# A change to a kernel

A Trainium2 kernel in raw Bass. Each change is traced through the code before it is run; then its result is given, and at the end why.

## The inputs

From the reference program:

~~~python
kernel_name = 'mk_seq_postln_d2_jaxref_r4_7f6b8a'
~~~

The reference program's inputs, by name, type and shape:

~~~text
L0_attn_x: float32 [2, 1024, 512]
L0_attn_wq: float32 [512, 512]
L0_attn_wk: float32 [512, 512]
L0_attn_wv: float32 [512, 512]
L0_attn_wo: float32 [512, 512]
L0_attn_lambda_q1: float32 [16]
L0_attn_lambda_k1: float32 [16]
L0_attn_lambda_q2: float32 [16]
L0_attn_lambda_k2: float32 [16]
L0_attn_subln_w: float32 [32]
L0_ffn_gate_w: int32 [2048, 512]
L0_ffn_gate_scale: float32 [2048]
L0_ffn_up_w: int32 [2048, 512]
L0_ffn_up_scale: float32 [2048]
L0_ffn_down_w: int32 [512, 2048]
L0_ffn_down_scale: float32 [512]
L1_attn_Wq: float32 [512, 512]
L1_attn_Wk: float32 [128, 512]
L1_attn_Wv: float32 [128, 512]
L1_attn_Wo: float32 [512, 512]
L1_attn_lambda_q1: float32 [16]
L1_attn_lambda_k1: float32 [16]
L1_attn_lambda_q2: float32 [16]
L1_attn_lambda_k2: float32 [16]
L1_attn_ln_w: float32 [32]
L1_ffn_weight: float32 [512, 512]
L1_ffn_scale_weight: float32 [512]
L1_ffn_bias: float32 [512]
~~~

## The kernel

This version passes the check below. Parts that the changes do not touch are left out, as marked.

~~~python
import math
from contextlib import ExitStack
import concourse.bass as bass
from concourse import mybir
F32 = mybir.dt.float32
BF16 = mybir.dt.bfloat16
I32 = mybir.dt.int32
F32R = mybir.dt.float32r
ALU = mybir.AluOpType
ACT = mybir.ActivationFunctionType
AX = mybir.AxisListType
ds = bass.ds
P = 128
B, T, D = 2, 1024, 512
TOK = B * T
KD = D // P
CH = 512
NCH = TOK // CH
NT = TOK // P
HD = 16
VD = 2 * HD
NH = D // VD
KV_HEADS = 4
PARTS = 2
# ... lines 25 to 28 left out
SROWS = len(Q_PART) * HD
FROWS = SROWS + 2
HALF = P // 2
STACK_LOADS = 2 * (len(Q_PART) + len(K_PART))
KT = T // P
QC = T // CH
QPC = CH // P
HEADS = B * NH
SBUF_ALIGN = 32
GT = 2
GROUPS = FT // GT
GROUP_BUFFERS = 2
H_SIZE = GROUP_BUFFERS * GT * CH
WRITTEN_OUT = 6
GW = KD * GT * P
EPS = 1e-5
LAMBDA_INIT = 0.8 - 0.6 * math.exp(-0.3 * 12)
# ... lines 46 to 56 stand in the diff
class Layer:
    def __init__(self, name, k_dims, v_dims, causal, pattern, first_pairs, copied_after):
        self.name, self.k_dims, self.v_dims, self.causal = name, k_dims, v_dims, causal
        self.k_heads = 2 if k_dims == D else 1
        self.q_tiles, self.k_tiles = D // P, k_dims // P
        self.units = NCH * (self.q_tiles + self.k_tiles)
        tiles = list(range(self.q_tiles + self.k_tiles))
        early = [0, self.q_tiles] + [m for m in tiles if m not in (0, self.q_tiles)]
        self.tile = [(c, m) for c in range(NCH) for m in (early if c else tiles)]
        self.steps = [(qc, kt, max(0, kt - QPC * qc) * P if causal else 0)
                      for qc in range(QC) for kt in range(QPC * (qc + 1) if causal else KT)]
        self.pairs = []
        for qt in range(KT):
            keys = (qt + 1) * P if causal else T
            for kc in range(-(-keys // CH)):
                self.pairs.append((qt, kc, min(CH, keys - kc * CH), causal and kc == qt // QPC))
        self.masking = [u for u, x in enumerate(self.pairs) if x[3]]
        self.qc_last = [max(s for s, x in enumerate(self.steps) if x[0] == qc) for qc in range(QC)]
        self.pattern, self.first_pairs, self.copied_after = pattern, first_pairs, copied_after
        self.items = self.projections() + self.heads()
        later = [x[1] for x in self.items[self.items.index(("shift", 0)):] if x[0] == "unit"]
        self.shift_store = later[1] if len(later) > 1 else None
        self.filled_at, self.bank_at = {}, {}
        bank = fills = 0
        for item in self.items:
            if item[0] == "pair":
                self.bank_at["maxima", *item[1:], 0], self.bank_at["maxima", *item[1:], 1] = bank, bank + 1
                fills += 1
                self.filled_at["maxima", *item[1:], 0] = self.filled_at["maxima", *item[1:], 1] = fills
                bank += 2
            elif item[0] in ("maxima", "shift", "turn"):
                fills += 1
                self.bank_at[item], self.filled_at[item] = bank, fills
                bank += 1
    def projections(self):
        MT = self.q_tiles + self.k_tiles
# ... lines 93 to 100 stand in the diff
            out.append(item)
            if shift_at == i:
                out.append(("shift", 0))
            while i >= start and at * (len(work) - start) < self.first_pairs * (i + 1 - start):
                out.append(("pair", *divmod(at, len(self.pairs))))
                at += 1
                if at == len(self.pairs):
                    shift_at = i + 1
        return out
    def heads(self):
        S, U = len(self.steps), len(self.pairs)
        done = {"score": [SUM_LAG] * 2, "maxima": [self.first_pairs] * 2, "sum": 0, "shift": 1}
        out, turns = [("score", *divmod(i, S), sub) for i in range(SUM_LAG) for sub in range(2)], []
        def take(name, size, sub):
            at = done[name][sub]
            done[name][sub] += 1
            if at < HEADS * size:
                out.append((name, *divmod(at, size), sub))
        for _ in range(HEADS):
            for what in self.pattern:
                if what in "SUV":
                    for _ in range(2 if what == "S" else 1):
                        take("score", S, 0 if done["score"][0] == done["score"][1] else 1)
                elif what in "PQR":
                    for sub in {"P": (0, 1), "Q": (0,), "R": (1,)}[what]:
                        take("maxima", U, sub)
                elif what == "X" and done["shift"] < HEADS:
                    out.append(("shift", done["shift"]))
                    done["shift"] += 1
                elif what == "T" and turns:
                    out.append(("turn", *turns.pop(0)))
                elif what == "W":
                    n, s = divmod(done["sum"], S)
                    out.append(("sum", n, s))
                    done["sum"] += 1
                    if s in self.qc_last:
                        turns.append((n, self.qc_last.index(s)))
        return out + [("turn", *t) for t in turns]
    def masked_before(self, n, u):
        at = self.masking.index(u)
        return (n, self.masking[at - 1]) if at else (n - 1, self.masking[-1])
    def v_column(self, n):
        tile = (n // NH) * KT
        col = (n % NH) * VD if self.v_dims == D else ((n % NH) // (NH // KV_HEADS)) * VD
# ... lines 145 to 154 stand in the diff
        self.offset = -(-nc.sbuf_base // SBUF_ALIGN) * SBUF_ALIGN
        self.whole = ctx.enter_context(nc.sbuf_tensor(name, [P, size], F32))
    def taken_by(self, user, shape, dtype, at=0):
        return self.nc.alloc_sbuf_tensor_at(f"{self.name}_{user}", shape, dtype, offset=self.offset + 4 * at)
class Split:
    def __init__(self, hi, lo):
        self.hi, self.lo = hi, lo
    def __getitem__(self, at):
        return Split(self.hi[at], self.lo[at])
def product(pe, out, terms, start=True, stop=True):
    passes = [x for lhs, rhs in terms for x in ((lhs.hi, rhs.hi), (lhs.hi, rhs.lo), (lhs.lo, rhs.hi))]
    for i, (lhs, rhs) in enumerate(passes):
        last = pe.matmul(out, lhs, rhs, start=start and i == 0, stop=stop and i == len(passes) - 1)
    return last
def wait_from_first(engine, semaphore, count):
    if not isinstance(count, int) or count > 0:
        engine.wait_ge(semaphore, count)
def attention_phase(nc, L, xT, q_parts_d, k_parts_d, v_sb, attn_area, w_first, neg_lambda, C, early_q, early_k, loads, w_d=None,
                    x_stage=None, xT_d=None):
    S, U, KH, MT = len(L.steps), len(L.pairs), L.k_heads, L.q_tiles + L.k_tiles
    PAIRS = HEADS // 2
    widths = [D, L.k_dims, L.v_dims]
    first_load = xT_d is not None
    attn = attn_area.whole
    with ExitStack() as ctx:
        sb = lambda n, s, d: ctx.enter_context(nc.sbuf_tensor(f"{L.name}_{n}", s, d))
        ps = lambda n, s, d: ctx.enter_context(nc.psum_tensor(f"{L.name}_{n}", s, d))
        sem = lambda n: ctx.enter_context(nc.semaphore(f"{L.name}_{n}"))
        w_at = [KD * sum(widths[:i]) for i in range(3)]
        staged = [attn_area.whole[:, w_first + at:w_first + at + KD * x].rearrange("p (k n) -> p k n", k=KD)
                  for at, x in zip(w_at, widths)]
        w_area = Area(ctx, nc, f"{L.name}_w_hi", max(KD * sum(widths), PRING * 2 * CH + CH + 2 * QPC * VD))
        w = [Split(w_area.taken_by(f"w{n}", [P, KD, x], F32R, at),
                   attn_area.taken_by(f"{L.name}_w{n}_lo", [P, KD, x], F32R, w_first + at))
             for n, at, x in zip("qkv", w_at, widths)]
        part = [[sb(f"part{r}{i}", [P, CH], F32R) for i in range(PARTS)] for r in range(PART_BUFFERS)]
        q = [early_q] + [xT.hi[:, 2 * (i % 2):2 * (i % 2) + 2, (i // 2) * T:(i // 2 + 1) * T] for i in range(PAIR_RING)]
        k = [early_k] + [xT.lo[:, 2 * (i % 2):2 * (i % 2) + KH, (i // 2) * T:(i // 2 + 1) * T] for i in range(PAIR_RING)]
        prob = [w_area.taken_by(f"prob{i}", [P, 2, CH], F32, i * 2 * CH) for i in range(PRING)]
        sums = w_area.taken_by("sums", [P, CH], F32, PRING * 2 * CH)
        half = w_area.taken_by("half", [P, QPC, 2, VD], F32, PRING * 2 * CH + CH)
        ones_rows = attn_area.taken_by(f"{L.name}_ones_rows", [2, T], F32R, NT * D - T)
        ones = sb("ones", [P, VD], F32)
        maxima = sb("maxima", [P, 2, 2 * KT, 2], F32)
        shift = sb("shift", [P, 2 * KT], F32)
        shift_rows = [sb(f"shift_rows{i}", [2 * KT, P], F32R) for i in range(2)]
        if L.causal:
# ... lines 202 to 209 stand in the diff
            w_in, x_in = [None, sem("w_in1"), sem("w_in2")], [None] + [sem(f"x_in{c}") for c in range(1, NCH)]
            pool_hi, pool_lo = sem("pool_hi"), sem("pool_lo")
        split_hi, split_lo = sem("split_hi"), sem("split_lo")
        qk_done, v_done, v_kept = sem("qk_done"), sem("v_done"), sem("v_kept")
        part_hi, part_lo = sem("part_hi"), sem("part_lo")
        stored = [sem(f"stored{r}") for r in range(PART_BUFFERS)]
        q_in = [sem(f"q_in{i}") for i in range(PAIR_RING + 1)]
        shift_in = sem("shift_in")
        ready = sem("ready")
        scored, exped, masked, summed, out_copied = (sem("scored"), sem("exped"), sem("masked"), sem("summed"),
                                                     sem("out_copied"))
        filled, freed = sem("filled"), sem("freed")
        shift_made, shift_copied = sem("shift_made"), sem("shift_copied")
        out_recip, out_kept = sem("out_recip"), sem("out_kept")
        loaded = sem("loaded")
        block = ctx.enter_context(nc.Block())
        jobs = [(staged[0][:, i, :], w[0][:, i, :], None) for i in range(KD)]
        if first_load:
            jobs += [(x_stage[:, i, 0:CH], xT[:, i, 0:CH], None) for i in range(KD)]
# ... lines 229 to 231 left out
        def slot(p):
            return 1 + (p - 1) % PAIR_RING if p else 0
# ... lines 234 to 236 left out
        def diagonal(s):
            qc, kt, _ = L.steps[s]
            return L.causal and kt >= QPC * qc
        def selected(n, s):
            return n * sum(diagonal(i) for i in range(S)) + sum(diagonal(i) for i in range(s + 1))
        @block.sync
        def _(sp):
            def load(p):
                i = slot(p)
# ... lines 246 to 248 left out
                elif p > PAIR_RING:
                    sp.wait_ge(scored, (p - PAIR_RING + 1) * 4 * S)
                else:
                    wait_stored(QC * MT)
                    sp.wait_ge(v_done, NT // B * ((i - 1) // 2 + 1))
                for sub in range(2):
                    for at in range(len(Q_PART)):
                        rows = slice(HALF * sub + at * HD, HALF * sub + (at + 1) * HD)
                        kept = slice(Q_PART[at] * HD, (Q_PART[at] + 1) * HD)
                        first = 4 * p + sub
                        sp.dma_start(q[i][rows, :, :].bitcast(F32), q_parts_d[first:first + 3:2, kept, :].rearrange("s r t -> r s t")
# ... lines 260 to 262 left out
                        sp.dma_start(k[i][rows, :, :].bitcast(F32), k_parts_d[heads, kept, :].rearrange("s r t -> r s t")
                                     ).then_inc(q_in[i], 16)
                    if p <= PAIR_RING:
                        for h in range(KH):
                            sp.dma_start(k[i][HALF * sub + SROWS:HALF * sub + FROWS, h, :].bitcast(F32),
                                         ones_rows[:, :].bitcast(F32)).then_inc(q_in[i], 16)
            def shift_row(n):
                sp.wait_ge(shift_copied, 2 * (n + 1))
                for sub in range(2):
                    for i in range(2):
                        row = HALF * sub + SROWS + i
                        sp.dma_start(q[slot(n // 2)][row:row + 1, n % 2, :].bitcast(F32),
                                     shift_rows[i][sub * KT:(sub + 1) * KT, :].bitcast(F32)).then_inc(shift_in, 16)
            def load_w(i):
                sp.dma_start(staged[i], w_d[i].rearrange("(k p) n -> p k n", p=P)).then_inc(w_in[i], 16)
            def load_x(c):
                cols = slice(c * CH, (c + 1) * CH)
                sp.dma_start(x_stage[:, :, cols], xT_d.rearrange("(k p) n -> p k n", p=P)[:, :, cols]
                             ).then_inc(x_in[c], 16)
            def store(u):
                c, m = L.tile[u]
                dst, mm, dims = (q_parts_d, m, D) if m < L.q_tiles else (k_parts_d, m - L.q_tiles, L.k_dims)
                first = (c // QC) * (dims // HD) + mm * (P // HD)
                sp.wait_ge(part_lo, u + 1)
                for i in range(PARTS):
                    sp.dma_start(dst[first:first + P // HD, i * HD:(i + 1) * HD, (c % QC) * CH:(c % QC + 1) * CH],
                                 part[u % PART_BUFFERS][i][:, :].bitcast(F32)).then_inc(stored[u % PART_BUFFERS], 16)
            def wait_stored(units):
                for r in range(PART_BUFFERS):
                    sp.wait_ge(stored[r], 16 * PARTS * len(range(r, units, PART_BUFFERS)))
# ... lines 293 to 297 left out
            for what, *at in L.items:
                if what == "unit":
# ... lines 300 to 304 left out
                elif what == "values" and at[0] in (NT // B - 1, NT // B + QPC - 1):
                    load(1 + at[0] // (NT // B))
                elif what == "score":
# ... lines 308 to 310 left out
            wait_stored(L.units)
            load(3)
            load(4)
            for n in range(1, HEADS):
# ... lines 315 to 317 left out
            sp.wait_ge(shift_in, 64 * HEADS)
        @block.gpsimd
        def _(pool):
            pool.memset(ones_rows[:, :].bitcast(F32), 1.0).then_inc(ready, 1)
            if L.causal:
                pool.memset(mask[:, :], 0.0).then_inc(mask_made, 1)
                pool.wait_ge(mask_made, 1)
                pool.affine_select(out=mask[:, CH - P:CH], in_=mask[:, CH - P:CH], compare_op=ALU.is_ge, fill=MASKED,
                                   base=0, pattern=[[-1, P]], channel_multiplier=1).then_inc(mask_made, 1)
            if first_load:
                for c in range(1, NCH):
                    pool.wait_ge(x_in[c], 16)
                    for i in range(KD):
                        at = (slice(None), i, slice(c * CH, (c + 1) * CH))
                        pool.tensor_copy(xT.hi[at], x_stage[at]).then_inc(pool_hi, 1)
                        pool.wait_ge(pool_hi, (c - 1) * KD + i + 1)
                        pool.tensor_tensor(xT.lo[at], x_stage[at], xT.hi[at], ALU.subtract).then_inc(pool_lo, 1)
            for n in range(HEADS):
                for s in range(S):
# ... lines 337 to 343 stand in the diff
                    pool.wait_ge(summed, 2 * S)
                    for dst, src in loads:
                        pool.dma_start(dst, src).then_inc(loaded, 16)
            pool.wait_ge(loaded, 16 * len(loads))
        @block.tensor
        def _(pe):
            def take_bank(item):
                if L.bank_at[item] >= RING:
                    pe.wait_ge(freed, L.bank_at[item] - RING + 1)
            def pair(n, u, subs=(0, 1)):
                qt, kc, keys, _ = L.pairs[u]
                i = slot(n // 2)
                if u == 0:
                    pe.wait_ge(q_in[i], pair_loaded(n // 2))
                for sub in subs:
                    take_bank(("maxima", n, u, max(subs)))
                    rows = slice(HALF * sub, HALF * sub + SROWS)
                    filling = pe.matmul(p_ring[:, L.bank_at["maxima", n, u, sub] % RING, 0:keys],
                                        q[i][rows, n % 2, qt * P:(qt + 1) * P],
                                        k[i][rows, L.k_head(n), kc * CH:kc * CH + keys], start=True, stop=True)
                filling.then_inc(filled, 1)
            def turn_shift(n):
                pe.wait_ge(shift_made, n + 1)
                take_bank(("shift", n))
                pe.matmul(p_ring[0:2 * KT, L.bank_at["shift", n] % RING, 0:P], shift[:, :], C.ident[:, :], start=True,
# ... lines 369 to 383 stand in the diff
                step = n * S + s
                first, final = kt == 0, s == L.qc_last[qc]
                if step == 0:
                    pe.wait_ge(v_kept, NT)
                if first and n + qc:
                    pe.wait_ge(out_copied, QC * n + qc)
# ... lines 390 to 396 stand in the diff
                    for i, lhs in enumerate((v, ones[:, :])):
                        r0 = (2 * sub + i) * VD
                        summing = pe.matmul(p_out[r0:r0 + VD, off:CH], lhs, prob[step % PRING][:, sub, off:CH],
                                            start=first, stop=final)
                summing.then_inc(summed, 1)
            def turn(n, qc):
                pe.wait_ge(out_copied, QC * n + qc + 1)
                take_bank(("turn", n, qc))
                for i in range(QPC):
# ... lines 406 to 417 stand in the diff
                    pe.wait_ge(split_lo, qk_jobs)
                if first_load and c and m == 0:
# ... lines 420 to 435 stand in the diff
                if what == "unit":
                    unit(*at)
                elif what == "values":
                    values(*at)
                elif what == "pair":
                    pair(*at)
                elif what == "maxima":
                    pair(*at[:2], at[2:])
                elif what == "score":
                    score(*at)
                elif what == "sum":
                    sum_up(*at)
                elif what == "turn":
                    turn(*at)
                else:
                    turn_shift(*at)
        @block.scalar
        def _(act):
            def copy_out(n, qc):
                act.wait_ge(summed, n * S + L.qc_last[qc] + 1)
                if n + qc:
# ... lines 457 to 470 stand in the diff
                    act.wait_ge(came, 16)
                act.activation(to.hi, src, ACT.Copy).then_inc(split_hi, 1)
            for what, *at in L.items:
                if what == "unit":
                    u = at[0]
# ... lines 476 to 497 stand in the diff
                qt, kc, keys, masking = L.pairs[u]
                if u == 0 and n >= 2:
                    dve.wait_ge(shift_made, n - 1)
                for sub in subs:
                    dve.wait_ge(filled, L.filled_at["maxima", n, u, sub])
                    to = maxima[:, n % 2, sub * KT + qt, kc:kc + 1]
                    scores = p_ring[:, L.bank_at["maxima", n, u, sub] % RING, 0:keys]
                    if masking:
                        if (n, u, sub) == (0, L.masking[0], 0):
                            dve.wait_ge(mask_made, 2)
                        before = (n, u) > (0, L.masking[0]) and L.masked_before(n, u)
                        if before:
                            dve.wait_ge(freed, L.bank_at["maxima", before[0], before[1], sub] + 1)
                        dve.tensor_tensor_reduce(masked_scores[sub][:, 0:keys], scores, mask[:, CH - keys:CH], 1.0, MASKED,
# ... lines 512 to 514 left out
            def make_shift(n):
                dve.wait_ge(freed, max(L.bank_at["maxima", n, U - 1, sub] for sub in range(2)) + 1)
                if n:
                    dve.wait_ge(filled, L.filled_at["shift", n - 1])
                dve.tensor_reduce(shift[:, :], maxima[:, n % 2, :, :], AX.X, ALU.max, negate=True).then_inc(shift_made, 1)
            def copy_shift(n):
                turned = p_ring[0:2 * KT, L.bank_at["shift", n] % RING, 0:P]
                dve.wait_ge(filled, L.filled_at["shift", n])
# ... lines 523 to 530 left out
            def keep(n, qc):
                kept, bank = QC * n + qc, L.bank_at["turn", n, qc]
                dve.wait_ge(filled, L.filled_at["turn", n, qc])
                cols = p_ring[:, bank % RING, :].rearrange("p (b s w) -> p b s w", b=QPC, s=2)
                if kept:
                    dve.wait_ge(out_kept, kept)
                dve.reciprocal(recip[:, :, :, 0], cols[:, :, :, VD]).then_inc(out_recip, 1)
                dve.wait_ge(out_recip, kept + 1)
                dve.tensor_tensor(half[:, :, :, :], cols[:, :, :, 0:VD], recip[:, :, :, :].to_broadcast([P, QPC, 2, VD]),
                                  ALU.mult).then_inc(freed, 1)
                dve.wait_ge(freed, bank + 1)
                tiles = attn[:, :].rearrange("p (t c) -> p t c", c=D)
                tile = (n // NH) * KT + qc * QPC
                to = tiles[:, tile:tile + QPC, (n % NH) * VD:(n % NH + 1) * VD]
                dve.scalar_tensor_tensor(
                    out=to, in0=half[:, :, 1, :], scalar=neg_lambda, in1=half[:, :, 0, :],
                    op0=ALU.mult, op1=ALU.add).then_inc(out_kept, 1)
            dve.memset(ones[:, :], 1.0).then_inc(ready, 1)
            dve.memset(maxima[:, :, :, :], -3e38).then_inc(ready, 1)
            dve.wait_ge(ready, 3)
            for i, (src, to, _) in enumerate(jobs):
                dve.wait_ge(split_hi, i + 1)
                dve.tensor_tensor(to.lo, src, to.hi, ALU.subtract).then_inc(split_lo, 1)
            for what, *at in L.items:
# ... lines 555 to 561 stand in the diff
                    if at[1] == U - 1:
                        make_shift(at[0])
                elif what == "maxima":
                    reduce(*at[:2], at[2:])
                    if at[1] == U - 1 and L.bank_at[what, *at] > L.bank_at[what, *at[:2], 1 - at[2]]:
                        make_shift(at[0])
                elif what == "shift":
                    copy_shift(*at)
                elif what == "turn":
                    keep(*at)
def tile_pipeline(engine, *stages, written_out=WRITTEN_OUT):
    def step(i, par, live=lambda t: True):
        for lag, f in stages:
            if live(i - lag):
                f(i - lag, (par - lag) % 2)
    for i in range(written_out):
        step(i, i % 2, lambda t: t >= 0)
    if written_out < NT:
        with engine.Fori(0, (NT - written_out) // 2, 1) as j:
            for par in range(2):
                step(2 * j + (written_out + par), par)
    for i in range(NT, NT + max(lag for lag, _ in stages)):
        step(i, i % 2, lambda t: t < NT)
def mix_phase(nc, name, attn, wo_area, norm_w, x, xT, C, loads, convert=None):
    with ExitStack() as ctx:
        sb = lambda n, s, d: ctx.enter_context(nc.sbuf_tensor(f"{name}_{n}", s, d))
        ps = lambda n, s, d: ctx.enter_context(nc.psum_tensor(f"{name}_{n}", s, d))
        sem = lambda n: ctx.enter_context(nc.semaphore(f"{name}_{n}"))
        wo_stage = wo_area.whole[:, :].rearrange("p (k n) -> p k n", k=KD)
        wo = Split(sb("wo_hi", [P, KD, D], F32R), wo_area.taken_by(f"{name}_wo_lo", [P, KD, D], F32R))
        square = sb("square", [P, D], F32)
# ... lines 593 to 595 left out
        normed = [sb(f"normed{i}", [P, D], F32) for i in range(2)]
# ... lines 597 to 602 left out
        p_nT = ps("p_nT", [P, 2, KD, P], F32)
        p_o = ps("p_o", [P, 2, D], F32)
        p_yT = ps("p_yT", [P, 2, KD, P], F32)
# ... lines 606 to 613 left out
        block = ctx.enter_context(nc.Block())
# ... lines 615 to 623 left out
        def _(dve):
            def invert(t, par):
# ... lines 626 to 630 left out
                dve.tensor_tensor(normed[par][:, :].rearrange("p (h w) -> p h w", w=VD),
                                  attn[:, ds(t * D, D)].rearrange("p (h w) -> p h w", w=VD),
                                  inv_rms[:, :].unsqueeze(2).to_broadcast([P, NH, VD]), ALU.mult).then_inc(scaled, 1)
# ... lines 634 to 649 left out
            def mean_squares(t, par):
                dve.wait_ge(squared, t + 1)
                wait_from_first(dve, rooted, t)
                dve.tensor_reduce(mean_sq[:, :], square[:, :].rearrange("p (h w) -> p h w", w=VD), AX.X,
# ... lines 654 to 673 left out
        def _(act):
            def root(t, par):
                act.wait_ge(summed, t + 1)
                wait_from_first(act, inverted, t)
                act.activation(rms[:, :], mean_sq[:, :], ACT.Sqrt, bias=C.eps[:, 0:1], scale=1.0 / VD
                               ).then_inc(rooted, 1)
            def deviation(t, par):
                act.wait_ge(stat2, t + 1)
                wait_from_first(act, rstd_done, t)
                act.activation(std[:, :], mv[:, 1:2], ACT.Sqrt, bias=C.eps[:, 0:1]).then_inc(std_done, 1)
            def turned_value(t, par):
                act.wait_ge(turned, t + 1)
                wait_from_first(act, projected, t - 1)
                act.activation(normed_T[par].hi[:, :, :], p_nT[:, par, :, :], ACT.Copy).then_inc(turned_hi, 1)
            def squares(t, par):
                wait_from_first(act, summed, t)
                act.activation(square[:, :], attn[:, ds(t * D, D)], ACT.Square).then_inc(squared, 1)
# ... lines 691 to 694 left out
            def y_value(t, par):
                act.wait_ge(y_turned, t + 1)
                act.activation(xT.hi[:, :, ds(t * P, P)], p_yT[:, par, :, :], ACT.Copy).then_inc(y_hi, 1)
            for k in range(KD):
                act.wait_ge(wo_scaled, k + 1)
                act.activation(wo.hi[:, k, :], wo_stage[:, k, :], ACT.Copy).then_inc(wo_hi, 1)
# ... lines 701 to 703 left out
        def _(pe):
            def turn(t, par):
                pe.wait_ge(scaled, t + 1)
                wait_from_first(pe, turned_lo, t - 1)
                for i in range(KD):
                    last = pe.transpose(p_nT[:, par, i, :], normed[par][:, i * P:(i + 1) * P], C.ident[:, :])
                last.then_inc(turned, 1)
            def project(t, par):
                pe.wait_ge(turned_lo, t + 1)
                wait_from_first(pe, added, t - 1)
                product(pe, p_o[:, par, :], [(normed_T[par][:, i, :], wo[:, i, :]) for i in range(KD)]
                        ).then_inc(projected, 1)
            def turn_y(t, par):
                pe.wait_ge(y_done, t + 1)
                wait_from_first(pe, y_lo, t - 1)
                for i in range(KD):
                    last = pe.transpose(p_yT[:, par, i, :], x[:, t, i * P:(i + 1) * P], C.ident[:, :])
                last.then_inc(y_turned, 1)
            pe.wait_ge(wo_lo, KD)
            tile_pipeline(pe, (3, project), (5, turn_y), (1, turn), written_out=NT)
def convert_weights(pool, area, done=None):
    for i in range(3):
        piece = area.whole[:, i * GW:(i + 1) * GW]
        converted = pool.tensor_scalar(piece, piece.bitcast(I32), 1.0, -ZERO_POINT, ALU.mult, ALU.add)
        if done is not None:
            converted.then_inc(done, 1)
def ffn_group_loads(stage, weights, g):
    gate, up, down = weights
    cut = lambda i, **sizes: stage[:, i * GW:(i + 1) * GW].rearrange("p (k n) -> p k n", **sizes)
    return [(cut(0, k=KD), gate[:, :, ds(g * (GT * P), GT * P)]), (cut(1, k=KD), up[:, :, ds(g * (GT * P), GT * P)]),
            (cut(2, k=GT), down[:, ds(g * GT, GT), :])]
def ffn_phase(nc, weights, areas, d_scale, room, scales, x, xT, C, loads):
    name = "ffn"
    with ExitStack() as ctx:
        sb = lambda n, s, d: ctx.enter_context(nc.sbuf_tensor(f"{name}_{n}", s, d))
        ps = lambda n, s, d: ctx.enter_context(nc.psum_tensor(f"{name}_{n}", s, d))
        sem = lambda n: ctx.enter_context(nc.semaphore(f"{name}_{n}"))
        w = [Split(sb(f"w{i}_hi", [P, 3 * GW], F32R), area.taken_by("lo", [P, 3 * GW], F32R))
             for i, area in enumerate(areas)]
        stage = [area.whole[:, :].bitcast(I32) for area in areas]
        real = [area.whole[:, :] for area in areas]
        cut = lambda i, part, **sizes: Split(*(a[:, part * GW:(part + 1) * GW].rearrange("p (k n) -> p k n", **sizes)
                                               for a in (w[i].hi, w[i].lo)))
        wg, wu, wd = ([cut(i, part, k=k) for i in range(2)] for part, k in ((0, KD), (1, KD), (2, GT)))
        h_shape = [P, GROUP_BUFFERS, GT, CH]
        h = Split(room.taken_by("h_hi", h_shape, F32R), room.taken_by("h_lo", h_shape, F32R, H_SIZE))
        h_full = [sb(f"h{i}", [P, CH], F32) for i in range(2)]
        silu = [sb(f"silu{i}", [P, CH], F32) for i in range(2)]
# ... lines 752 to 755 left out
        p_g = ps("p_g", [P, 2, CH], F32)
        p_u = ps("p_u", [P, 2, CH], F32)
        p_d = ps("p_d", [P, QPC, D], F32)
# ... lines 759 to 766 left out
        block = ctx.enter_context(nc.Block())
# ... lines 768 to 794 left out
        def _(pe):
            def gate_up(n, c, par):
                for i in range(GT):
                    m = n * GT + i
                    at = slice(c * CH, (c + 1) * CH)
                    wait_from_first(pe, silu_done, m - 1)
                    product(pe, p_g[:, i % 2, :], [(wg[par][:, k, i * P:(i + 1) * P], xT[:, k, at]) for k in range(KD)]
                            ).then_inc(g_done, 1)
                    wait_from_first(pe, h_done, m - 1)
                    product(pe, p_u[:, i % 2, :], [(wu[par][:, k, i * P:(i + 1) * P], xT[:, k, at]) for k in range(KD)]
                            ).then_inc(u_done, 1)
            def down(n, c, par, banks):
                pe.wait_ge(h_lo, GT * n + GT)
                for t in range(QPC):
                    wait_from_first(pe, added, n * QPC + t + 1 - banks)
                    product(pe, p_d[:, t % banks, :],
                            [(h[:, c % 2, i, t * P:(t + 1) * P], wd[par][:, i, :]) for i in range(GT)]
                            ).then_inc(d_done, 1)
            def turn(c):
                for t in range(QPC):
# ... lines 815 to 817 left out
                    for i in range(KD):
                        last = pe.transpose(p_yT[:, t % 2, i, :], x[:, u, i * P:(i + 1) * P], C.ident[:, :])
                    last.then_inc(y_turned, 1)
            def group(g, par):
                pe.wait_ge(w_lo, 3 * g + 3)
                for c in range(NCH):
# ... lines 824 to 828 left out
                    if isinstance(g, int) and g and c >= 2:
                        turn(c - 2)
            over_groups(pe, group)
            down(GROUPS * NCH - 1, NCH - 1, 1, 2)
            turn(NCH - 2)
            turn(NCH - 1)
        @block.scalar
        def _(act):
            def gate_up(g, c, par):
                n = g * NCH + c
                for i in range(GT):
# ... lines 840 to 848 left out
                    act.activation(h.hi[:, c % 2, i, :], h_full[i % 2][:, :], ACT.Copy).then_inc(h_hi, 1)
            def prepare(g, par, i):
# ... lines 851 to 855 left out
                act.activation(w[par].hi[:, piece], real[par][:, piece], ACT.Copy).then_inc(w_hi, 1)
            def deviation(c):
                act.wait_ge(stat2, (c + 1) * QPC)
                wait_from_first(act, rstd_done, c)
                act.activation(std[:, :], mv[:, :, 1], ACT.Sqrt, bias=C.eps[:, 0:1]).then_inc(std_done, 1)
# ... lines 861 to 865 left out
            def y_value(c):
                for t in range(QPC):
                    u = c * QPC + t
                    act.wait_ge(y_turned, u + 1)
                    act.activation(xT.hi[:, :, u * P:(u + 1) * P], p_yT[:, t % 2, :, :], ACT.Copy).then_inc(y_hi, 1)
# ... lines 871 to 889 left out
        def _(dve):
# ... lines 891 to 935 left out
            def prepare(g, par, i):
# ... lines 937 to 940 left out
                if i == 2:
                    wait_from_first(dve, w_real, 3 * g)
                    for k in range(GT):
                        cols = slice(2 * GW + k * D, 2 * GW + (k + 1) * D)
# ... lines 945 to 968 left out
def linear_phase(nc, w_area, scale, bias, x, xT, out_d, C):
    name = "lin"
    BANKS = 4
    with ExitStack() as ctx:
        sb = lambda n, s, d: ctx.enter_context(nc.sbuf_tensor(f"{name}_{n}", s, d))
        ps = lambda n, s, d: ctx.enter_context(nc.psum_tensor(f"{name}_{n}", s, d))
        sem = lambda n: ctx.enter_context(nc.semaphore(f"{name}_{n}"))
        w_stage = w_area.whole[:, :].rearrange("p (k n) -> p k n", k=KD)
        w = Split(sb("w_hi", [P, KD, D], F32R), w_area.taken_by("lin_w_lo", [P, KD, D], F32R))
# ... lines 978 to 981 left out
        p_o = ps("p_o", [P, 2, D], F32)
# ... lines 983 to 987 left out
        block = ctx.enter_context(nc.Block())
        tile = lambda t: x[:, ds(t, 1), :].squeeze(1)
        @block.sync
        def _(sp):
            for t in range(NT):
                sp.wait_ge(y_done, t + 1)
                sp.dma_start(out_d[t * P:(t + 1) * P, :], x[:, t, :]).then_inc(stored, 16)
            sp.wait_ge(stored, 16 * NT)
        @block.gpsimd
        def _(pool):
            with pool.Fori(0, NT, 1) as t:
                pool.tensor_tensor(tile(t), tile(t), bias, ALU.add).then_inc(biased, 1)
        @block.tensor
        def _(pe):
            def project(t, par):
                wait_from_first(pe, added, t - 1)
                product(pe, p_o[:, par, :], [(xT[:, i, t * P:(t + 1) * P], w[:, i, :]) for i in range(KD)]
                        ).then_inc(o_done, 1)
            pe.wait_ge(w_lo, KD)
            tile_pipeline(pe, (0, project), written_out=NT)
        @block.scalar
        def _(act):
            def deviation(t, par):
                act.wait_ge(stat2, t + 1)
                wait_from_first(act, rstd_done, t)
                act.activation(std[:, :], mv[:, 1:2], ACT.Sqrt, bias=C.eps[:, 0:1]).then_inc(std_done, 1)
# ... lines 1014 to 1017 left out
            for k in range(KD):
                act.wait_ge(w_scaled, k + 1)
                act.activation(w.hi[:, k, :], w_stage[:, k, :], ACT.Copy).then_inc(w_hi, 1)
# ... lines 1021 to 1049 left out
def setup_phase(nc, C, lambdas, neg_lambda, norm_ws, norm_w, loads):
    with ExitStack() as ctx:
        sb = lambda n, s, d: ctx.enter_context(nc.sbuf_tensor(f"set_{n}", s, d))
        sem = lambda n: ctx.enter_context(nc.semaphore(f"set_{n}"))
# ... lines 1054 to 1059 left out
        block = ctx.enter_context(nc.Block())
        @block.sync
        def _(sp):
            for dst, src in loads:
                sp.dma_start(dst, src).then_inc(rest_in, 16)
            for l in range(2):
# ... lines 1066 to 1069 left out
                for i in range(P // VD):
                    sp.dma_start(norm_w[i * VD:(i + 1) * VD, l:l + 1], norm_ws[l].unsqueeze(1)).then_inc(rest_in, 16)
            sp.wait_ge(rest_in, 16 * (len(loads) + 2 * (P // VD)))
        @block.gpsimd
        def _(pool):
            pool.memset(C.ident[:, :], 0.0).then_inc(blank, 1)
            pool.memset(C.eps[:, :], EPS).then_inc(blank, 1)
            pool.wait_ge(blank, 2)
            pool.affine_select(out=C.ident[:, :], in_=C.ident[:, :], compare_op=ALU.not_equal, fill=1.0, base=0,
# ... lines 1079 to 1090 left out
        def _(act):
            act.wait_ge(products, 2)
            act.activation(lam[:, :, :], dots[:, :, :], ACT.Exp).then_inc(exps, 1)
def program(nc, A, out):
    dram = lambda n, s, d: nc.dram_tensor(n, s, d, kind="Internal").ap()
    q_parts = [dram(f"q_parts{l}", (B * D // HD, PARTS * HD, T), F32) for l in range(2)]
    k_parts = [dram(f"k_parts{l}", (B * L.k_dims // HD, PARTS * HD, T), F32) for l, L in enumerate((L0, L1))]
    x0 = A["L0_attn_x"].rearrange("b t d -> (b t) d")
    out = out.rearrange("b t d -> (b t) d")
    with ExitStack() as ctx:
        sb = lambda n, s, d: ctx.enter_context(nc.sbuf_tensor(n, s, d))
        C = Constants()
        C.ident = sb("ident", [P, P], F32)
        C.eps = sb("eps", [P, 1], F32)
# ... lines 1105 to 1107 left out
        x_area = Area(ctx, nc, "x", NT * D)
        x = x_area.whole
        x_tiles = x[:, :].rearrange("p (t c) -> p t c", c=D)
        xT_rooms = [Area(ctx, nc, f"xT{i}", KD * TOK) for i in range(2)]
        xT = Split(*(room.taken_by("all", [P, KD, TOK], F32R) for room in xT_rooms))
        attn_area = Area(ctx, nc, "attn", NT * D)
        attn = attn_area.whole
        wo_area = Area(ctx, nc, "wo", KD * D)
# ... lines 1116 to 1119 left out
        setup_phase(
            nc, C, [[A[f"L{l}_attn_lambda_{x}"] for x in ("q1", "k1", "q2", "k2")] for l in range(2)], neg_lambda,
            [A["L0_attn_subln_w"], A["L1_attn_ln_w"]], norm_w,
            [(attn[:, 0:KD * D].rearrange("p (k n) -> p k n", k=KD), by_k(qkv0_w[0])),
             (x_stage[:, :, 0:CH], by_k(A["x_T"])[:, :, 0:CH]),
             (scales[:, 0, :], A["L0_ffn_gate_scale_T"]), (scales[:, 1, :], A["L0_ffn_up_scale_T"])])
        with ExitStack() as layer:
            v_sb = layer.enter_context(nc.sbuf_tensor("v_all0", [P, NT * L0.v_dims], F32))
            attention_phase(nc, L0, xT, q_parts[0], k_parts[0], v_sb, attn_area, 0, neg_lambda[0][:, 0:1], C,
                            x_area.taken_by("early_q", [P, 2, TOK], F32R)[:, :, 0:T],
                            x_area.taken_by("early_k", [P, 2, TOK], F32R, 2 * TOK)[:, :, 0:T],
                            [(x_tiles, x0.rearrange("(t p) d -> p t d", p=P)), (wo_stage, by_k(A["L0_attn_wo_T"]))],
                            qkv0_w, x_stage, A["x_T"])
        with ExitStack() as layer:
            ffn_areas = [Area(layer, nc, f"ffn_w{i}", 3 * GW) for i in range(2)]
            d_scale = layer.enter_context(nc.sbuf_tensor("d_scale", [P, D], F32))
            w_gud = [by_k(A[f"L0_ffn_{w}_w_T"]) for w in ("gate", "up", "down")]
            loads = [(d_scale[:, :], A["L0_ffn_down_scale"].partition_broadcast(P))]
            mix_phase(nc, "mix0", attn, wo_area, norm_w[:, 0:1], x_tiles, xT, C,
                      loads + ffn_group_loads(ffn_areas[0].whole[:, :].bitcast(I32), w_gud, 0), ffn_areas[0])
            qkv1_loads, w_at = [], 2 * H_SIZE
            for w in ("Wq", "Wk", "Wv"):
                src = by_k(A[f"L1_attn_{w}_T"])
                width = KD * src.shape[2]
                qkv1_loads.append((attn[:, w_at:w_at + width].rearrange("p (k n) -> p k n", k=KD), src))
                w_at += width
            ffn_phase(nc, w_gud, ffn_areas, d_scale, attn_area, scales, x_tiles, xT, C, qkv1_loads)
        with ExitStack() as layer:
            v_sb = layer.enter_context(nc.sbuf_tensor("v_all1", [P, NT * L1.v_dims], F32))
# ... lines 1149 to 1151 left out
            attention_phase(nc, L1, xT, q_parts[1], k_parts[1], v_sb, attn_area, 2 * H_SIZE, neg_lambda[1][:, 0:1], C,
                            early_q[:, :, :], early_k[:, :, :], [(wo_stage, by_k(A["L1_attn_Wo_T"]))])
            early.close()
            lin_area = Area(layer, nc, "lin_w", KD * D)
            lin_rows = layer.enter_context(nc.sbuf_tensor("lin_rows", [P, 2, D], F32))
            mix_phase(nc, "mix1", attn, wo_area, norm_w[:, 1:2], x_tiles, xT, C,
# ... lines 1158 to 1160 left out
            linear_phase(nc, lin_area, lin_rows[:, 0, :], lin_rows[:, 1, :], x_tiles, xT, out, C)
# ... lines 1162 to 1167 left out
def kernel(**inputs):
# ... lines 1169 to 1181 left out
    out = nc.dram_tensor("out", (B, T, D), F32, kind="ExternalOutput").ap()
# ... lines 1183 to 1185 left out
~~~

## The check

Each version is built for the chip and then run in the instruction-level simulator with its race detector on. The run must end, and the outputs must be finite and agree with the reference within bounds. A version can fail by a data race, a semaphore race, a deadlock, NaN or inf, wrong values, a read of memory that it has not written, or a refusal by the build. The simulator fills memory that was never written with NaN and refuses most reads of bytes that still belong to an earlier tile.

## Change 1, to the kernel above

~~~diff
--- before.py
+++ after.py
@@ -46,11 +46,11 @@
 MASKED = -1e30
 ZERO_POINT = 128.0
 PRING = 4
-RING = 4
-SCORE_BANKS = 3
-WORK_BANKS = 4
+RING = 3
 PAIR_RING = 4
 SUM_LAG = 2
+QK_BANKS = 3
+V_BANKS = 2
 PART_BUFFERS = 3
 EARLY_UNITS = 4
 LOAD_SLOTS = 6
@@ -93,8 +93,6 @@
         work = []
         for c in range(NCH):
             work += [("unit", c * MT + m) for m in range(MT)] + [("values", c * QPC + t) for t in range(QPC)]
-        self.work_at = {x: i % WORK_BANKS for i, x in enumerate(work)}
-        self.work_ahead = {x: work[i - WORK_BANKS] if i >= WORK_BANKS else None for i, x in enumerate(work)}
         out, at, shift_at = [], 0, None
         start = MT + QPC + EARLY_UNITS - 1 + LOAD_SLOTS
         for i, item in enumerate(work):
@@ -145,10 +143,10 @@
         return tile, col
     def k_head(self, n):
         return n % 2 if self.k_heads == 2 else 0
-L0 = Layer("l0", D, D, False, "SQRWTURSQRWWVUQVQRWWQRQUVURWQRVUQVWURQVURWXVURQWWQVQRSWUVURQRWVUQVPWWUVQRURWWTV",
-           24, (5, 3))
-L1 = Layer("l1", D // 4, D // 4, True, "QQRSWRSQRUVQWRSUQRWWTSQVWXTRSUPWWRPSQVWWRQUVPSQURWWWV",
-           20, (5, 3))
+L0 = Layer("l0", D, D, False, "SQWPSRWRSQQVWRSUPWTRSQWWPSSQWTWURSQRWXVUQVWUVPQWWPUVQVWQRWSURPWWRURV",
+           24, (2, 1))
+L1 = Layer("l1", D // 4, D // 4, True, "VUPWSQRSTWQRWWSPSWQQSQSQWXTWRSVQRWRSPUWRQWRSURRWWQV",
+           20, (1, 1))
 class Area:
     def __init__(self, ctx, nc, name, size):
         self.nc, self.name = nc, name
@@ -202,8 +200,10 @@
             masked_scores = [sb(f"masked_scores{i}", [P, CH], BF16) for i in range(2)]
             mask, mask_made = sb("mask", [P, CH], F32), sem("mask_made")
         recip = sb("recip", [P, QPC, 2, 1], F32)
-        p_work = ps("p_work", [P, WORK_BANKS, CH], F32)
-        p_score, p_out = p_work[:, 0:SCORE_BANKS, :], p_work[:, SCORE_BANKS, :]
+        p_work = ps("p_work", [P, QK_BANKS + V_BANKS, CH], F32)
+        p_qk, p_v = p_work[:, 0:QK_BANKS, :], p_work[:, QK_BANKS:QK_BANKS + V_BANKS, :]
+        p_score = p_work[:, 0:4, :].rearrange("p (i s) c -> p i s c", s=2)
+        p_out = p_work[:, 4, :]
         p_ring = ps("p_ring", [P, RING, CH], F32)
         w_in = x_in = 3 * [None]
         if first_load:
@@ -337,7 +337,7 @@
                     if diagonal(s):
                         off = L.steps[s][2]
                         part = prob[(n * S + s) % PRING][:, :, off:off + P]
-                        pool.wait_ge(exped, 2 * (n * S + s + 1))
+                        pool.wait_ge(exped, n * S + s + 1)
                         pool.affine_select(out=part, in_=part, compare_op=ALU.is_ge, fill=0.0, base=0,
                                            pattern=[[0, 2], [1, P]], channel_multiplier=-1).then_inc(masked, 1)
                 if n == 1:
@@ -369,15 +369,17 @@
                           stop=True).then_inc(filled, 1)
             def score(n, s, sub):
                 qc, kt, off = L.steps[s]
-                i, at = slot(n // 2), 2 * (n * S + s) + sub
-                if at < SCORE_BANKS:
-                    pe.wait_ge(v_kept, NT - WORK_BANKS + 1 + at)
-                else:
-                    pe.wait_ge(exped, at - SCORE_BANKS + 1)
+                i, step = slot(n // 2), n * S + s
+                if step == 0:
+                    pe.wait_ge(part_lo, L.units)
+                elif step == 1:
+                    pe.wait_ge(v_kept, NT - 1)
                 if s == 0 and sub == 0:
                     pe.wait_ge(shift_in, 64 * (n + 1))
+                if step >= 2:
+                    pe.wait_ge(exped, step - 1)
                 rows = slice(HALF * sub, HALF * sub + FROWS)
-                pe.matmul(p_score[:, at % SCORE_BANKS, off:CH], k[i][rows, L.k_head(n), kt * P:(kt + 1) * P],
+                pe.matmul(p_score[:, step % 2, sub, off:CH], k[i][rows, L.k_head(n), kt * P:(kt + 1) * P],
                           q[i][rows, n % 2, qc * CH + off:(qc + 1) * CH], start=True, stop=True).then_inc(scored, 1)
             def sum_up(n, s):
                 qc, kt, off = L.steps[s]
@@ -390,7 +392,7 @@
                 if diagonal(s):
                     pe.wait_ge(masked, selected(n, s))
                 else:
-                    pe.wait_ge(exped, 2 * (step + 1))
+                    pe.wait_ge(exped, step + 1)
                 tile, col = L.v_column(n)
                 v = v_sb[:, (tile + kt) * L.v_dims + col:(tile + kt) * L.v_dims + col + VD]
                 for sub in range(2):
@@ -406,12 +408,6 @@
                     turning = pe.transpose(p_ring[:, L.bank_at["turn", n, qc] % RING, i * P:(i + 1) * P],
                                            sums[:, i * P:(i + 1) * P], C.ident[:, :])
                 turning.then_inc(filled, 1)
-            def wait_work_bank(*item):
-                ahead = L.work_ahead[item]
-                if ahead and ahead[0] == "unit":
-                    pe.wait_ge(part_lo, ahead[1] + 1)
-                elif ahead:
-                    pe.wait_ge(v_kept, ahead[1] + 1)
             def unit(u):
                 c, m = L.tile[u]
                 if u == 0:
@@ -420,16 +416,18 @@
                     pe.wait_ge(pool_lo, KD * c)
                 if u == L.q_tiles:
                     pe.wait_ge(split_lo, qk_jobs + KD)
-                wait_work_bank("unit", u)
+                if u >= QK_BANKS:
+                    pe.wait_ge(part_lo, u + 1 - QK_BANKS)
                 lhs, mm = (w[0], m) if m < L.q_tiles else (w[1], m - L.q_tiles)
-                product(pe, p_work[:, L.work_at["unit", u], :],
+                product(pe, p_qk[:, u % QK_BANKS, :],
                         [(lhs[:, i, mm * P:(mm + 1) * P], xT[:, i, c * CH:(c + 1) * CH]) for i in range(KD)]
                         ).then_inc(qk_done, 1)
             def values(t):
                 if t == 0:
                     pe.wait_ge(split_lo, qk_jobs + 2 * KD)
-                wait_work_bank("values", t)
-                product(pe, p_work[:, L.work_at["values", t], 0:L.v_dims],
+                if t >= V_BANKS:
+                    pe.wait_ge(v_kept, t + 1 - V_BANKS)
+                product(pe, p_v[:, t % V_BANKS, 0:L.v_dims],
                         [(xT[:, i, t * P:(t + 1) * P], w[2][:, i, :]) for i in range(KD)]).then_inc(v_done, 1)
             pe.wait_ge(ready, 3)
             for what, *at in L.items:
@@ -457,14 +455,13 @@
                     before = ("turn", n, qc - 1) if qc else ("turn", n - 1, QC - 1)
                     act.wait_ge(filled, L.filled_at[before])
                 act.activation(sums[:, :], p_out[:, :], ACT.Copy).then_inc(out_copied, 1)
-            def exp(n, s, sub):
+            def exp(n, s):
                 qc, kt, off = L.steps[s]
                 step = n * S + s
-                at = 2 * step + sub
-                act.wait_ge(scored, at + 1)
+                act.wait_ge(scored, 2 * (step + 1))
                 if step >= PRING:
                     act.wait_ge(summed, step - PRING + 1)
-                act.activation(prob[step % PRING][:, sub, off:CH], p_score[:, at % SCORE_BANKS, off:CH], ACT.Exp,
+                act.activation(prob[step % PRING][:, :, off:CH], p_score[:, step % 2, :, off:CH], ACT.Exp,
                                scale=HD ** -0.5).then_inc(exped, 1)
             for i, (src, to, came) in enumerate(jobs):
                 if came:
@@ -476,22 +473,21 @@
                     act.wait_ge(qk_done, u + 1)
                     if u >= PART_BUFFERS:
                         act.wait_ge(stored[u % PART_BUFFERS], 16 * PARTS * (u // PART_BUFFERS))
-                    act.activation(part[u % PART_BUFFERS][0][:, :], p_work[:, L.work_at["unit", u], :], ACT.Copy
+                    act.activation(part[u % PART_BUFFERS][0][:, :], p_qk[:, u % QK_BANKS, :], ACT.Copy
                                    ).then_inc(part_hi, 1)
                 elif what == "values":
                     t = at[0]
                     act.wait_ge(v_done, t + 1)
-                    act.activation(v_sb[:, t * L.v_dims:(t + 1) * L.v_dims], p_work[:, L.work_at["values", t], 0:L.v_dims], ACT.Copy
+                    act.activation(v_sb[:, t * L.v_dims:(t + 1) * L.v_dims], p_v[:, t % V_BANKS, 0:L.v_dims], ACT.Copy
                                    ).then_inc(v_kept, 1)
             copies = {}
             for n in range(HEADS):
                 for qc, s in enumerate(L.qc_last):
-                    at = 2 * (n * S + s) + 1 + L.copied_after[qc]
-                    copies.setdefault(min(at, 2 * HEADS * S - 1), []).append((n, qc))
-            for at in range(2 * HEADS * S):
-                exp(*divmod(at // 2, S), at % 2)
-                for done in copies.get(at, []):
-                    copy_out(*done)
+                    copies.setdefault(min(n * S + s + L.copied_after[qc], HEADS * S - 1), []).append((n, qc))
+            for step in range(HEADS * S):
+                exp(*divmod(step, S))
+                for at in copies.get(step, []):
+                    copy_out(*at)
         @block.vector
         def _(dve):
             def reduce(n, u, subs=(0, 1)):
@@ -555,7 +551,7 @@
                 if what == "unit":
                     u = at[0]
                     dve.wait_ge(part_hi, u + 1)
-                    dve.tensor_tensor(part[u % PART_BUFFERS][1][:, :], p_work[:, L.work_at["unit", u], :],
+                    dve.tensor_tensor(part[u % PART_BUFFERS][1][:, :], p_qk[:, u % QK_BANKS, :],
                                       part[u % PART_BUFFERS][0][:, :], ALU.subtract).then_inc(part_lo, 1)
                 elif what == "pair":
                     reduce(*at)
~~~

### Trace

1. Hunks in order.
   - Constants: RING 4 to 3; SCORE_BANKS and WORK_BANKS go; QK_BANKS = 3 and V_BANKS = 2 come.
   - `projections`: the `work_at` and `work_ahead` tables go.
   - L0 and L1: new `pattern` strings; `copied_after` becomes (2, 1) and (1, 1).
   - PSUM: `p_work` has 5 banks, with views `p_qk` (0-2), `p_v` (3-4), `p_score` (0-3 as two pairs) and `p_out` (4).
   - Pool: the `exped` wait now counts one per step.
   - PE `score`: new waits on `part_lo`, `v_kept` and `exped`; output goes to `p_score[:, step % 2, sub, ...]`.
   - PE `sum_up`: waits `exped >= step + 1`.
   - PE `unit` and `values`: `wait_work_bank` goes; waits on `part_lo` and `v_kept` take its place.
   - ACT `exp`: one activation covers both subs; the copy schedule counts steps.
   - ACT and DVE readers of the projection banks are re-indexed.

2. PSUM space. `p_work` is 5 banks of 512 fp32 and `p_ring` is 3, so 8 in all, which is what the Trainium skill's PSUM page gives per partition. It fits exactly.

3. Does `unit` overwrite a bank still being read? Unit 3 writes bank 0 after `part_lo >= 1`, which DVE raises once it has subtracted unit 0. DVE's read itself follows `part_hi >= 1`, so ACT's read is over too. The last unit u waits for `part_lo >= u - 2`, the same distance. `values(2)` writes bank 3 after `v_kept >= 1`, and `values(15)` writes bank 4 after `v_kept >= 14`, when t = 13 is kept. Both hold.

4. Do the first scores meet projection data? Step 0 writes banks 0 and 1 after `part_lo >= L.units`, so all `p_qk` readers are done. Step 1 writes banks 2 and 3. Bank 3 was last used by t = 14, and `v_kept >= 15` covers t = 14. `p_out`, bank 4, was last used by t = 15, and sum step 0 waits for `v_kept >= NT`. These waits sit on the one PE queue ahead of the writes.

5. Does score reuse hold? Step 2 returns to banks 0 and 1 after `exped >= 1`, so exp step 0 has finished. Step 100 waits for `exped >= 99`, so exp 98, the same parity, is over. `exp` waits for `scored >= 2 * (step + 1)`, which needs both subs. Its operand is a 3-D PSUM view whose sub step is one bank along the free dimension; partitions remain in dim 0. That is an ordinary read, and its output `prob[...][:, :, off:CH]` has the same shape.

6. `exped` consumers. The pool waits for `n * S + s + 1` and the sum for `step + 1`; both match one increment per step. For reuse of `prob`, exp step waits for `summed >= step - 3`, so sum step - 4 is done. No stale factor of two is printed.

7. Ring of 3. A pair with second bank b + 1 waits for `freed >= b - 1`, so banks up to b - 2 are free. With ring 3, banks b and b + 1 take the places of b - 3 and b - 2, both of which are free. The pair fits.

8. L0 pattern counts. S = QC * KT = 16 steps, `qc_last` = [7, 15]. Split by its sums, the string reads: S Q W0, P S R W1, R S Q Q V W2, R S U P W3, T, R S Q W4, W5, P S S Q W6, T, W7, U R S Q R W8, X V U Q V W9, U V P Q W10 W11, P U V Q V W12, Q R W13, S U R P W14 W15, R U R V. That is 16 W and 32 half-scores. P + Q = 6 + 10 = 16 and P + R = 6 + 10 = 16. The counts agree.

9. Is sum 8 reachable with `copied_after[0]` = 2? `sum_up(0, 8)` has `first`, so it waits for `out_copied >= 1`. ACT does `copy_out(0, 0)` after exp step 7 + 2 = 9. Before W8 there are 19 half-scores beyond the initial 2 steps, so steps 0 to 10 are scored. Exp 9 can run, and its `summed >= 6` is met by W5. `copy_out(0, 0)` waits for `summed >= 8`, met by W7. Since n + qc = 0 there is no `filled` wait. This passes.

10. Where do the turns fall? In head 0 both T letters come before W7, while `turns` is empty, so `elif what == "T" and turns` emits nothing. W7 appends (0, 0) and W15 appends (0, 1). Head 1 pops (0, 0) only at its first T, which stands after W3 of head 1, and (0, 1) at the T between W6 and W7.

11. Who needs turn (0, 0)? `copy_out(0, 1)` overwrites the single `sums` buffer. With n + qc = 1 it takes `before = ("turn", n, qc - 1)`, which is (0, 0), and does `act.wait_ge(filled, L.filled_at[before])`. That count includes turn (0, 0)'s own increment and all earlier fills in item order. Every `filled` increment comes from PE in that same order, so no other fill can make up the count.

12. Who needs `copy_out(0, 1)`? `sum_up(1, 0)` is W0 of head 1: kt = 0, n + qc = 1, so PE does `pe.wait_ge(out_copied, QC * n + qc)`, which is 2. The increments are `copy_out(0, 0)` for 1 and `copy_out(0, 1)` for 2.

13. The cycle: PE stands at W0 of head 1 for `out_copied >= 2`. ACT stands in `copy_out(0, 1)`, placed after exp step 16, waiting for the `filled` count of turn (0, 0). That turn lies behind W0 to W3 of head 1 on the same PE queue, which cannot move. DVE and the pool post neither count. Do the omitted lines matter? All the waits in the cycle and the item builder for heads are printed.

14. Does the earlier pattern show the same shape? It ends "WWTV", so its last T emits (n, 0) before the next head's W0, and the T after W0 emits (n - 1, 1). The new L0 string has no T between W7 and the end of the head.

15. L1, briefly. S = 12 and `qc_last` = [3, 11]. The string gives W0, S Q R S T, W1, Q R W2 W3, and a T after W5. Turn (n, 0) comes out after W5, before the next W0, and (n - 1, 1) before W1. `sum_up(n, 4)` needs `copy_out(n, 0)`, which waits for turn (n - 1, 1), already issued. L1 has no such cycle, but L0 runs first.

16. Weighing. Bank sharing, score reuse and `exped` counts close. The L0 order makes PE and ACT wait on each other at the start of head 1 on every schedule, before any output is stored. The forecast is a deadlock in the first attention phase.

Verdict before the run: it deadlocks (chance of passing: 4 in 100).

### Result

The version deadlocked.

~~~text
DeadlockException: Deadlock detected!
simulate(): machine quiescent with 18 timeline(s) still parked — deadlock:
  core 0 I-10761: parked on SemWait { wait: SyncWait { sync_type: semaphore, id: 134, ant_name: Some("l0_filled"), wait_mode: sem_ge_imm, wait_value: Some(60), wait_reg: None }, receive_overhead_ns: 7 }
  core 0 I-1642: parked on SemWait { wait: SyncWait { sync_type: semaphore, id: 133, ant_name: Some("l0_out_copied"), wait_mode: sem_ge_imm, wait_value: Some(2), wait_reg: None }, receive_overhead_ns: 12 }
  core 0 I-344: parked on SemWait { wait: SyncWait { sync_type: semaphore, id: 137, ant_name: Some("l0_shift_copied"), wait_mode: sem_ge_imm, wait_value: Some(6), wait_reg: None }, receive_overhead_ns: 0 }
[cut]
~~~

## Trying a fix

Step 13 found it: PE's `l0_out_copied` 2 is its wait at head 1's W0. `l0_filled` 60 is DVE's next maxima behind it; ACT's wait, recounted as 69, is in the cut part. Turn (n, 0) must precede W0, so the L0 T before W7 moves behind it.

~~~diff
--- before.py
+++ after.py
@@ -144,5 +144,5 @@
     def k_head(self, n):
         return n % 2 if self.k_heads == 2 else 0
-L0 = Layer("l0", D, D, False, "SQWPSRWRSQQVWRSUPWTRSQWWPSSQWTWURSQRWXVUQVWUVPQWWPUVQVWQRWSURPWWRURV",
+L0 = Layer("l0", D, D, False, "SQWPSRWRSQQVWRSUPWTRSQWWPSSQWWTURSQRWXVUQVWUVPQWWPUVQVWQRWSURPWWRURV",
            24, (2, 1))
 L1 = Layer("l1", D // 4, D // 4, True, "VUPWSQRSTWQRWWSPSWQQSQSQWXTWRSVQRWRSPUWRQWRSURRWWQV",
~~~

The first T now emits (n - 1, 1), before W8 needs it, and the second emits (n, 0) after W7. The new risk is tight: 4 + 16 half-scores precede that turn, exactly the 20 that exp step 9 needs before `copy_out(n, 0)`. Letter counts and bank order rules stay. L1's order closes too. What remains is a fault in later, partly left-out code, hidden by the early stop; a pass is likely. Chance of passing: 88 in 100.

The patched version passed the check.

The run confirms that the moved T removes the deadlock and that no second fault of L0 or L1 fails the check; the patched version was not run on a chip. The patch cures the fault with one letter, adds no wait and gives up no part of the change. By the code, a T behind W8 would also issue (n, 0) before the next head's W0; that was not run.

## Why change 1 failed

The rule, from the code: no wait may need an increment queued behind its own dependant. With one `sums` buffer, turn (n, 0) has to be issued before the next head's W0. The Trainium skill's page on debugging hangs lists unsatisfiable semaphore waits as a cause, so a chip would hang too.

The same `copy_out` lines stand in the passing kernel, where the pattern's last T issues (n, 0) before the next head.

The trace in hindsight. Steps 10 to 13 decided it and hold: turn (0, 0) falls behind W0 to W3 of head 1, while that W0 needs `copy_out(0, 1)`. The counts of steps 8 and 9 hold too: 16 W, 32 half-scores, and 19 half-scores before W8. The failing run stopped in L0 and said nothing of L1. The patched version keeps the bank reuse of steps 3 to 5 and the L1 order of step 15, and its pass bears them out. No deciding step rested on left-out lines, though step 7 takes the `freed` increments of `reduce` and `copy_shift` on trust, as those lines are left out. The trace named no second fault, and the runs showed none.

To carry over. When a hand-written issue pattern is changed, expand it over two successive iterations and place each deferred item, such as a turn, against the first wait that depends on it; an item that slips into the next iteration can land behind an instruction that needs it on the same in-order queue.
